# A change to a kernel

A Trainium2 kernel in Tile for eight cores. Each change is traced through the code before it is run; then its result is given, and at the end why.

## The inputs

From the reference program:

~~~python
kernel_name = 'mk_macaron_d1_jaxref_r4_55c593'
_drawn_inputs = setup_float32
def setup_float32(seed: int=0):
    np.random.seed(seed)
    _w = jnp.asarray
    def _L0_attn_setup():
        import jax, jax.numpy as jnp
        import numpy as np
        B, L, D = (4, 512, 512)
        E, N, DT, DC = (1024, 16, 128, 4)
        EPS = 1e-05
        key = jax.random.key(0)
        ks = jax.random.split(key, 12)
        s = lambda k, shape, scale: jax.random.normal(k, shape, jnp.float32) * scale
        return {'x': jax.random.normal(ks[0], (B, L, D), jnp.float32), 'norm_w': jnp.ones((D,), jnp.float32), 'W_skip': s(ks[1], (E, D), 0.02), 'W_in': s(ks[2], (E, D), 0.02), 'conv_w': s(ks[3], (E, 1, DC), 0.1), 'conv_b': jnp.zeros((E,), jnp.float32), 'Wd1': s(ks[4], (DT, E), 0.02), 'Wd2': s(ks[5], (E, DT), 0.02), 'bd2': jnp.zeros((E,), jnp.float32), 'WB': s(ks[6], (N, E), 0.02), 'WC': s(ks[7], (N, E), 0.02), 'A_log': s(ks[8], (E, N), 0.5), 'W_D': jnp.ones((E,), jnp.float32), 'W_out': s(ks[9], (D, E), 0.02)}
    _L0_attn_in = _L0_attn_setup()
    def _L0_ffn_setup():
        import jax, jax.numpy as jnp
        import numpy as np
        def _sparsify_2to4(h):
            B, S, I = h.shape
            g = h.reshape(B, S, I // 4, 4)
            a = jnp.abs(g)
            _, idx = jax.lax.top_k(a, 2)
            pos = jnp.arange(4)
            mask = (pos == idx[..., 0:1]) | (pos == idx[..., 1:2])
            return (g * mask.astype(g.dtype)).reshape(B, S, I)
        key = jax.random.key(0)
        k1, k2, k3, k4 = jax.random.split(key, 4)
        B, S, H, I = (4, 512, 512, 2048)
        x = jax.random.normal(k1, (B, S, H), dtype=jnp.float32)
        w_gate = jax.random.normal(k2, (H, I), dtype=jnp.float32) / np.sqrt(H)
        w_up = jax.random.normal(k3, (H, I), dtype=jnp.float32) / np.sqrt(H)
        w_down = jax.random.normal(k4, (I, H), dtype=jnp.float32) / np.sqrt(I)
        return {'x': x, 'w_gate': w_gate, 'w_up': w_up, 'w_down': w_down}
    _L0_ffn_in = _L0_ffn_setup()
    _d = {'L0_attn_x': _L0_attn_in['x'], 'L0_attn_norm_w': _L0_attn_in['norm_w'], 'L0_attn_W_skip': _L0_attn_in['W_skip'], 'L0_attn_W_in': _L0_attn_in['W_in'], 'L0_attn_conv_w': _L0_attn_in['conv_w'], 'L0_attn_conv_b': _L0_attn_in['conv_b'], 'L0_attn_Wd1': _L0_attn_in['Wd1'], 'L0_attn_Wd2': _L0_attn_in['Wd2'], 'L0_attn_bd2': _L0_attn_in['bd2'], 'L0_attn_WB': _L0_attn_in['WB'], 'L0_attn_WC': _L0_attn_in['WC'], 'L0_attn_A_log': _L0_attn_in['A_log'], 'L0_attn_W_D': _L0_attn_in['W_D'], 'L0_attn_W_out': _L0_attn_in['W_out'], 'L0_ffn_w_gate': _L0_ffn_in['w_gate'], 'L0_ffn_w_up': _L0_ffn_in['w_up'], 'L0_ffn_w_down': _L0_ffn_in['w_down']}
    _x0 = _d['L0_attn_x']
    _d['L0_attn_x'] = jax.random.normal(jax.random.fold_in(jax.random.key(0), 1), (8, 512, 512), dtype=_x0.dtype)
    del _x0
    return _d
def setup_float32(seed=0):
    import zlib
    import numpy as np
    out = dict(_drawn_inputs(seed))
    spreads = {'L0_attn_norm_w': (1.0, 0.2),
     'L0_attn_conv_b': (0.0, 0.1),
     'L0_attn_bd2': (0.0, 0.1),
     'L0_attn_W_D': (1.0, 0.2)}
    factors = {}
    for name, (base, spread) in spreads.items():
        noise = np.random.default_rng([zlib.crc32(name.encode()), seed]).standard_normal(out[name].shape)
        drawn = base * np.exp(spread * noise) if base else spread * noise
        out[name] = jnp.asarray(drawn.astype(out[name].dtype))
    for name, factor in factors.items():
        out[name] = (out[name] * factor).astype(out[name].dtype)
    return out
def setup_inputs():
    return {k: jnp.asarray(v).astype(jnp.bfloat16) for k, v in setup_float32(0).items()}
~~~

## The kernel

This version passes the check below.

~~~python
import contextlib
import concourse.bass as bass
import concourse.tile as tile
from concourse import mybir
A = mybir.AluOpType
F = mybir.ActivationFunctionType
BF = mybir.dt.bfloat16
F32 = mybir.dt.float32
F16 = mybir.dt.float16
U16 = mybir.dt.uint16
ENG = mybir.EngineType
P = 128
L, D, I, E, N, DT = 512, 512, 2048, 1024, 16, 128
H = L // 2
ET = E // P
HS = 16.0
EPS = 1e-5
NG = 4
S = H + 2
RESET = 1e25
def input_shard_spec():
    return {"L0_attn_x": (("core_a", "core_b", "hbm"), None, None)}
def kernel(tc, ins, outs):
    nc = tc.nc
    x = ins["L0_attn_x"]
    out = outs[0]
    with (
        tc.sbuf_pool(name="const", bufs=1, reuse_waits="tile") as cp,
        tc.sbuf_pool(name="wts", bufs=1, reuse_waits="tile") as wp,
        tc.sbuf_pool(name="res", bufs=1, reuse_waits="tile") as rp,
        contextlib.ExitStack() as early,
        tc.psum_pool(name="psb", bufs=1) as pp,
        tc.tile_pool(name="scr", bufs=1, space=bass.MemoryType.DRAM) as dp,
        tc.manual_schedule(engines={ENG.PE, ENG.Activation, ENG.DVE, ENG.Pool}),
    ):
        ep0 = early.enter_context(tc.sbuf_pool(name="early0", bufs=1, side="right", reuse_waits="tile"))
        x_sb = ep0.tile([P, 4, D], BF, name="x_sb")
        xr = x[0].rearrange("(m p two) d -> two m p d", two=2, p=P)
        for m in range(4):
            (nc.sync if m < 2 else nc.scalar).dma_start(out=x_sb[:, m, :], in_=xr[m // 2, m % 2])
        negA = cp.tile([P, ET, N], F32, name="negA")
        alog = cp.tile([P, ET, N], BF, name="alog")
        with nc.allow_non_contiguous_dma(reason="small parameter"):
            nc.scalar.dma_start(out=alog[:], in_=ins["L0_attn_A_log"].rearrange("(t p) n -> p t n", p=P))
        tiny = cp.tile([P, 4], F32, name="tiny")
        nc.vector.memset(tiny[:], 0.0)
        nc.scalar.activation(negA[:], alog[:], F.Exp)
        nc.scalar.activation(tiny[:, 1:2], tiny[:, 0:1], F.Silu)
        ident = cp.tile([P, P], BF, name="ident")
        nc.gpsimd.memset(ident[:], 0.0)
        nc.gpsimd.affine_select(
            out=ident[:], in_=ident[:], compare_op=A.not_equal, fill=1.0, base=0,
            pattern=[[-1, P]], channel_multiplier=1,
        )
        mhalf = cp.tile([P, 1], F32, name="mhalf")
        nc.gpsimd.memset(mhalf[:], -0.5)
        ones16 = cp.tile([N, P], BF, name="ones16")
        nc.gpsimd.memset(ones16[:], 1.0)
        warm = cp.tile([P, 512], BF, name="warm")
        nc.vector.memset(warm[:], 0.0)
        wg = [wp.tile([P, 4, 512], BF, name=f"wg{g}") for g in range(4)]
        wu = [wp.tile([P, 4, 512], BF, name=f"wu{g}") for g in range(4)]
        wd = wp.tile([P, 4, 4, D], BF, name="wd")
        wgr = ins["L0_ffn_w_gate"].rearrange("(p k) i -> p k i", k=4)
        wur = ins["L0_ffn_w_up"].rearrange("(p k) i -> p k i", k=4)
        for g in range(4):
            nc.sync.dma_start(out=wg[g][:], in_=wgr[:, :, g * 512 : (g + 1) * 512])
            nc.sync.dma_start(out=wu[g][:], in_=wur[:, :, g * 512 : (g + 1) * 512])
        praw = {}
        def params(name, shape, src):
            raw = cp.tile([P, *shape], BF, name=name + "_r")
            with nc.allow_non_contiguous_dma(reason="small parameter"):
                nc.sync.dma_start(out=raw[:], in_=src)
            t = cp.tile([P, *shape], F32, name=name)
            praw[name] = (t, raw)
            return t
        normw = params("normw", [4], ins["L0_attn_norm_w"].rearrange("(k p) -> p k", p=P))
        convw = params("convw", [ET, 4], ins["L0_attn_conv_w"].rearrange("(t p) o c -> p t (o c)", p=P))
        wD = params("wD", [ET], ins["L0_attn_W_D"].rearrange("(t p) -> p t", p=P))
        convb = params("convb", [ET], ins["L0_attn_conv_b"].rearrange("(t p) -> p t", p=P))
        bd2 = params("bd2", [ET], ins["L0_attn_bd2"].rearrange("(t p) -> p t", p=P))
        wdr = ins["L0_ffn_w_down"].rearrange("(g p k) h -> g p k h", g=4, p=P)
        for g in range(4):
            nc.sync.dma_start(out=wd[:, g, :, :], in_=wdr[g])
        WskT = ep0.tile([P, 4, E], BF, name="WskT")
        xT2 = ep0.tile([P, 4, L], BF, name="xT2")
        ep = early.enter_context(tc.sbuf_pool(name="early", bufs=1, side="right", reuse_waits="tile"))
        WinT = ep.tile([P, 4, E], BF, name="WinT")
        dgc = ep.tile([P, ET, 4, P], BF, name="dgc")
        WoT = wp.tile([P, ET, D], BF, name="WoT")
        Wd1T = wp.tile([P, ET, DT], BF, name="Wd1T")
        Wd2T = wp.tile([P, E], BF, name="Wd2T")
        WBCT = wp.tile([P, ET, 2 * N], BF, name="WBCT")
        dgD = wp.tile([P, ET, P], BF, name="dgD")
        for k in range(4):
            nc.sync.dma_start_transpose(out=WinT[:, k, :], in_=ins["L0_attn_W_in"][:, k * P : (k + 1) * P])
        for k in range(4):
            nc.sync.dma_start_transpose(out=WskT[:, k, :], in_=ins["L0_attn_W_skip"][:, k * P : (k + 1) * P])
        for t in range(ET):
            cs = slice(t * P, (t + 1) * P)
            nc.sync.dma_start_transpose(out=WBCT[:, t, 0:N], in_=ins["L0_attn_WB"][:, cs])
            nc.sync.dma_start_transpose(out=WBCT[:, t, N:], in_=ins["L0_attn_WC"][:, cs])
            nc.sync.dma_start_transpose(out=Wd1T[:, t, :], in_=ins["L0_attn_Wd1"][:, cs])
        nc.sync.dma_start_transpose(out=Wd2T[:], in_=ins["L0_attn_Wd2"][:, :])
        for t in range(ET):
            nc.sync.dma_start_transpose(out=WoT[:, t, :], in_=ins["L0_attn_W_out"][:, t * P : (t + 1) * P])
        x1 = rp.tile([P, 4, D], F32, name="x1")
        PT = {}
        for i in range(2):
            PT[6 + i] = pp.tile([P, 512], F32, name=f"B{i}")
        def wides(pool, pre, n):
            for i in range(n):
                PT[f"w{i}"] = pool.tile([P, 4, H], F32, name=f"{pre}w{i}")
        def banks(pool, pre, ids):
            for i in ids:
                PT[i] = pool.tile([P, 512], F32, name=f"{pre}b{i}")
        def wide(i):
            return PT[f"w{i}"][:]
        def bank(i):
            return PT[i][:]
        def ln_stats(src, sp, m, eps):
            mv = sp.tile([P, 2], F32, name="mv", tag="mv", bufs=4)
            r = sp.tile([P, 1], F32, name="r", tag="r", bufs=4)
            ve = sp.tile([P, 1], F32, name="ve", tag="ve", bufs=4)
            st = sp.tile([P, 6], F32, name="st", tag="st", bufs=4)
            nc.vector.bn_stats(st[:], src[:, m, :])
            nc.vector.bn_aggr(mv[:], st[:])
            nc.vector.tensor_scalar(ve[:], mv[:, 1:2], eps, None, A.add)
            nc.gpsimd.tensor_tensor(r[:], ve[:], mhalf[:], op=A.pow)
            return mv, r
        def ln_apply(src, dst, m, mvr):
            mv, r = mvr
            nc.vector.tensor_scalar(dst[:, m, :], src[:, m, :], mv[:, 0:1], r[:], A.subtract, A.mult)
        def pe_transpose(xln, b, m, strided):
            pt = bank(b).bitcast(BF)[:, 0 : 4 * P].rearrange("p (k c) -> p k c", k=4)
            for k in range(4):
                src = xln[:, m, k::4] if strided else xln[:, m, k * P : (k + 1) * P]
                nc.tensor.transpose(pt[:, k, :], src, ident[:])
            return pt
        def evac(pt, xT, m):
            nc.vector.tensor_copy(xT[:, :, m * P : (m + 1) * P], pt)
        rot = [0]
        def gu_mm(xT, g, c0, w):
            pts = []
            for w_ in (wg, wu):
                i = rot[0] % 3
                rot[0] += 1
                pt = wide(i)[:, :, 0:w]
                for kk in range(4):
                    for k in range(4):
                        nc.tensor.matmul(
                            pt[:, kk, :], w_[g][:, k, kk::4],
                            xT[:, k, c0 : c0 + w], start=k == 0, stop=k == 3,
                        )
                pts.append(pt)
            return pts
        def gu_post(fp, pts, hs, g, c0, w, fast):
            pg, pu = pts
            def tl(name, n, dt):
                return fp.tile([P, n, H], dt, name=name, tag=name, bufs=2)[:, :, 0:w]
            s = tl("s", 4, BF)
            nc.scalar.activation(s, pg, F.Silu)
            uv = tl("uv", 4, F16)
            nc.scalar.activation(uv, pu, F.Copy, scale=1.0 / HS)
            h = tl("h", 4, F16)
            nc.vector.tensor_tensor(h, uv, s, op=A.mult)
            key = tl("key", 4, U16)
            for kk in range(4):
                nc.vector.tensor_scalar(
                    key[:, kk, :], h[:, kk, :].bitcast(U16), 0x7FFC, 3 - kk, A.bitwise_and, A.bitwise_or
                )
            mx = tl("mx", 2, U16)
            mn = tl("mn", 2, U16)
            nc.vector.tensor_tensor(mx, key[:, 0:2, :], key[:, 2:4, :], op=A.max)
            nc.vector.tensor_tensor(mn, key[:, 0:2, :], key[:, 2:4, :], op=A.min)
            ta = tl("ta", 1, U16)
            tb = tl("tb", 1, U16)
            nc.vector.tensor_tensor(ta, mx[:, 0:1, :], mx[:, 1:2, :], op=A.min)
            nc.vector.tensor_tensor(tb, mn[:, 0:1, :], mn[:, 1:2, :], op=A.max)
            nc.vector.tensor_tensor(ta, ta, tb, op=A.max)
            mask = tl("mask", 4, F16)
            nc.vector.tensor_tensor(mask, key, ta.to_broadcast([P, 4, w]), op=A.is_ge)
            (nc.vector if fast else nc.gpsimd).tensor_tensor(hs[g][:, :, c0 : c0 + w], h, mask, op=A.mult)
        def gu(fp, xT, hs, g, c0, w, fast=False):
            gu_post(fp, gu_mm(xT, g, c0, w), hs, g, c0, w, fast)
        def down_mm(hs, m, b, gs):
            po = bank(b)
            for g in gs:
                for kk in range(4):
                    nc.tensor.matmul(
                        po, hs[g][:, kk, m * P : (m + 1) * P], wd[:, g, kk, :],
                        start=g == 0 and kk == 0, stop=g == 3 and kk == 3, skip_group_check=True,
                    )
            return po
        ALL = range(4)
        f1ps = contextlib.ExitStack()
        with tc.sbuf_pool(name="f1", bufs=1, reuse_waits="tile") as fp:
            p6 = f1ps.enter_context(tc.psum_pool(name="psf1", bufs=1, reuse_waits="tile"))
            wides(p6, "f", 3)
            for i in range(14):
                nc.tensor.matmul(bank(6), warm[:, 0:P], warm[:], start=True, stop=True)
            xln = fp.tile([P, 4, D], BF, name="xln")
            xT = fp.tile([P, 4, L], BF, name="xT")
            hs = [fp.tile([P, 4, L], F16, name=f"hs{g}") for g in range(4)]
            for hf in range(2):
                ms = (2 * hf, 2 * hf + 1)
                mvs = [ln_stats(x_sb, fp, m, EPS) for m in ms]
                for m, mvr in zip(ms, mvs):
                    ln_apply(x_sb, xln, m, mvr)
                for m in ms:
                    evac(pe_transpose(xln, 6 + (m + 1) % 2, m, True), xT, m)
            nc.vector.tensor_scalar(negA[:], negA[:], -1.0, -1e-22, A.mult, A.min)
            def mk_dgc(t):
                nc.gpsimd.tensor_tensor(
                    dgc[:, t], ident[:].unsqueeze(1).to_broadcast([P, 4, P]),
                    praw["convw"][1][:, t, :].unsqueeze(2).to_broadcast([P, 4, P]), op=A.mult,
                )
            for g in ALL:
                pts = gu_mm(xT, g, 0, H)
                if g == 2:
                    for t, raw in praw.values():
                        nc.gpsimd.tensor_copy(t[:], raw[:])
                    nc.gpsimd.tensor_scalar(normw[:], normw[:], (1.0 + EPS) ** -0.5, None, A.mult)
                if g >= 2:
                    for t in range(2 * (g - 2), 2 * (g - 1)):
                        mk_dgc(t)
                gu_post(fp, pts, hs, g, 0, H, False)
            for g in ALL:
                pts = gu_mm(xT, g, H, H)
                if g < 3:
                    for t in range(4 + g, 5 + g if g < 2 else 8):
                        mk_dgc(t)
                for W in (WinT, WskT):
                    nc.vector.tensor_scalar(W[:, g, :], W[:, g, :], normw[:, g : g + 1], None, A.mult)
                gu_post(fp, pts, hs, g, H, H, g == 3)
            xln2 = fp.tile([P, 4, D], BF, name="xln2")
            E2 = EPS * EPS / (1.0 + EPS)
            def evac_x1(m, po):
                nc.vector.scalar_tensor_tensor(x1[:, m, :], po, 0.5 * HS, x_sb[:, m, :], A.mult, A.add)
            po = [None] * 4
            po[0] = down_mm(hs, 0, 6, ALL)
            evac_x1(0, po[0])
            mv0 = ln_stats(x1, fp, 0, E2)
            po[1] = down_mm(hs, 1, 7, ALL)
            ln_apply(x1, xln2, 0, mv0)
            evac_x1(1, po[1])
            mv1 = ln_stats(x1, fp, 1, E2)
            f1ps.close()
            p6 = f1ps.enter_context(tc.psum_pool(name="psm1", bufs=1, reuse_waits="tile"))
            banks(p6, "m", range(6))
            def proj(t, cs):
                for k in range(4):
                    nc.tensor.matmul(
                        bank(2 + t % 4)[:, cs], WinT[:, k, t * P : (t + 1) * P], xT2[:, k, cs],
                        start=k == 0, stop=k == 3, skip_group_check=True,
                    )
            po[2] = down_mm(hs, 2, 0, ALL)
            ln_apply(x1, xln2, 1, mv1)
            evac(pe_transpose(xln2, 6, 0, False), xT2, 0)
            evac_x1(2, po[2])
            mv2 = ln_stats(x1, fp, 2, E2)
            evac(pe_transpose(xln2, 7, 1, False), xT2, 1)
            ln_apply(x1, xln2, 2, mv2)
            po[3] = down_mm(hs, 3, 1, ALL)
            evac_x1(3, po[3])
            mv3 = ln_stats(x1, fp, 3, E2)
            evac(pe_transpose(xln2, 6, 2, False), xT2, 2)
            ln_apply(x1, xln2, 3, mv3)
            for t in range(4):
                proj(t, slice(0, 3 * P))
            evac(pe_transpose(xln2, 7, 3, False), xT2, 3)
            for t in range(4):
                proj(t, slice(3 * P, L))
            nc.gpsimd.tensor_tensor(
                dgD[:], ident[:].unsqueeze(1).to_broadcast([P, ET, P]),
                praw["wD"][1][:].unsqueeze(2).to_broadcast([P, ET, P]), op=A.mult,
            )
        with tc.sbuf_pool(name="mam", bufs=1, reuse_waits="tile") as mp:
            u = mp.tile([P, ET, L], BF, name="u")
            gt = mp.tile([P, ET, L], BF, name="gt")
            dgB = mp.tile([P, 2, N, P], BF, name="dgB")
            dgE = mp.tile([P, 2, N // 2, P], BF, name="dgE")
            Bbc = mp.tile([P, N // 2, H], BF, name="Bbc")
            Cbc = mp.tile([P, N, 2, H], BF, name="Cbc")
            cbb = mp.tile([P, H], BF, name="cbb")
            dl = mp.tile([P, ET, 3, S], BF, name="dl")
            du = mp.tile([P, ET, L], BF, name="du")
            bt = mp.tile([P, 4, N], F32, name="bt")
            nc.gpsimd.memset(dl[:, :, 0, H:], 0.0)
            nc.gpsimd.memset(dl[:, :, 2, 1:2], RESET)
            with tc.sbuf_pool(name="m1", bufs=1, reuse_waits="tile") as sp:
                p1 = bank(0)
                pBC = bank(1)[0 : 2 * N, :]
                ups = {}
                def conv(t):
                    up = ups[t]
                    pc = bank(6 + t % 2).rearrange("p (a k) -> p a k", a=2)
                    nc.tensor.matmul(pc, dgc[:, t, 3, :], up[:, :, 2:], start=True, stop=False, skip_group_check=True)
                    taps = [
                        (0, 2, 1, 1), (0, 1, 0, 1), (0, 0, 1, 0),
                        (1, 2, 0, 2), (1, 1, 1, 1), (1, 0, 0, 1),
                    ]
                    for i, (oh, c, ih, off) in enumerate(taps):
                        nc.tensor.matmul(
                            pc[:, oh, :], dgc[:, t, c, :], up[:, ih, off : off + H],
                            start=False, stop=i == len(taps) - 1, skip_group_check=True,
                        )
                    nc.scalar.activation(u[:, t, :], bank(6 + t % 2), F.Silu, bias=convb[:, t : t + 1])
                def acc(t):
                    st, sp_ = t == 0, t == ET - 1
                    nc.tensor.matmul(pBC, WBCT[:, t, :], u[:, t, :], start=st, stop=sp_, skip_group_check=True)
                    nc.tensor.matmul(p1, Wd1T[:, t, :], u[:, t, :], start=st, stop=sp_, skip_group_check=True)
                for t in range(ET + 2):
                    if t < ET:
                        b = 2 + t % 4
                        if t >= 4:
                            proj(t, slice(0, L))
                        up = sp.tile([P, 2, H + 2], BF, name="up", tag="up", bufs=3)
                        ups[t] = up
                        nc.gpsimd.memset(up[:, :, 0:2], 0.0)
                        nc.vector.tensor_copy(up[:, :, 2:], bank(b).rearrange("p (a k) -> p a k", a=2))
                    if 0 <= t - 1 < ET:
                        conv(t - 1)
                    if 0 <= t - 2 < ET:
                        acc(t - 2)
                BC = sp.tile([2 * N, L], BF, name="BC")
                nc.vector.tensor_copy(BC[:], pBC)
                d1 = sp.tile([P, L], BF, name="d1")
                nc.scalar.activation(tiny[:, 2:3], tiny[:, 0:1], F.Softplus)
                nc.scalar.copy(d1[:], p1)
                scr = dp.tile([2 * N, L], BF, name="scr")
                nc.sync.dma_start(out=scr[:], in_=BC[:])
                C2 = sp.tile([N, H], BF, name="C2")
                for n0 in range(0, N, NG):
                    if n0 % (2 * NG) == 0:
                        nc.sync.dma_start(
                            out=Bbc[:, n0 // 2 : n0 // 2 + NG, :],
                            in_=scr[n0 : n0 + NG, 0:H].unsqueeze(0).to_broadcast([P, NG, H]),
                        )
                    if n0 == 0:
                        nc.sync.dma_start(out=C2[:], in_=scr[N:, 0:H])
                    for a_, c0 in ((1, H), (0, 1)):
                        nc.sync.dma_start(
                            out=Cbc[:, n0 : n0 + NG, a_, :],
                            in_=scr[N + n0 : N + n0 + NG, c0 : c0 + H].unsqueeze(0).to_broadcast([P, NG, H]),
                        )
                def skip_mm(i):
                    t, k = i // 4, i % 4
                    nc.tensor.matmul(
                        bank(2 + t % 4), WskT[:, k, t * P : (t + 1) * P], xT2[:, k, :],
                        start=k == 0, stop=k == 3, skip_group_check=True,
                    )
                    if k == 3:
                        nc.vector.tensor_copy(gt[:, t, :], bank(2 + t % 4))
                def delta(t):
                    pd = bank(6 + t % 2)
                    nc.tensor.matmul(pd, Wd2T[:, t * P : (t + 1) * P], d1[:], start=True, stop=True, skip_group_check=True)
                    flat = dl[:, t].rearrange("p a s -> p (a s)")
                    dv = flat[:, 0 : 2 * (S + 1)].rearrange("p (a s) -> p a s", s=S + 1)[:, :, 0:H]
                    nc.scalar.activation(dv, pd.rearrange("p (a k) -> p a k", a=2), F.Softplus, bias=bd2[:, t : t + 1])
                    nc.gpsimd.tensor_tensor(dl[:, t, 2, 2 : H + 1], dl[:, t, 0, 1:H], dl[:, t, 1, 2 : H + 1], op=A.add)
                    nc.vector.tensor_tensor(
                        du[:, t, :].rearrange("p (a k) -> p a k", a=2), dv,
                        u[:, t, :].rearrange("p (a k) -> p a k", a=2), op=A.mult,
                    )
                def mk_dgB(lb, n0):
                    for n in range(n0, n0 + NG):
                        nc.vector.tensor_scalar(dgB[:, lb, n, :], ident[:], bt[:, 2 + lb, n : n + 1], None, A.mult)
                si = 0
                for _ in range(2):
                    skip_mm(si)
                    si += 1
                for t in range(ET):
                    delta(t)
                    if t == 0:
                        ptb = bank(0).bitcast(BF)[:, 0 : 4 * N].rearrange("p (a n) -> p a n", a=4)
                        for lb in range(4):
                            nc.tensor.transpose(ptb[:, lb, :], BC[0:N, lb * P : (lb + 1) * P], ident[0:N, 0:N])
                        nc.vector.tensor_copy(bt[:], ptb)
                        for lb in range(2):
                            mk_dgB(lb, 0)
                    if t >= 1:
                        for _ in range(2):
                            skip_mm(si)
                            si += 1
                cbs = sp.tile([N, H], BF, name="cbs")
                nc.vector.tensor_tensor(cbs[:], BC[0:N, 0:H], C2[:], op=A.mult)
                nc.tensor.matmul(bank(1)[:, 0:H], ones16[:], cbs[:], start=True, stop=True, skip_group_check=True)
                nc.vector.tensor_copy(cbb[:], bank(1)[:, 0:H])
                for c in range(2):
                    for lb in range(2):
                        nc.gpsimd.tensor_tensor(
                            dgE[:, lb, c * NG : (c + 1) * NG, :], ident[:].unsqueeze(1).to_broadcast([P, NG, P]),
                            bt[:, lb, (2 * c + 1) * NG : (2 * c + 2) * NG].unsqueeze(2).to_broadcast([P, NG, P]), op=A.mult,
                        )
                while si < 4 * ET:
                    skip_mm(si)
                    si += 1
                for n0 in range(NG, N, NG):
                    for lb in range(2):
                        mk_dgB(lb, n0)
            f1ps.close()
            early.close()
            with (
                tc.sbuf_pool(name="m3z", bufs=1, side="right", reuse_waits="tile") as zp,
                tc.sbuf_pool(name="m3", bufs=1, side="right", reuse_waits="tile") as sp,
            ):
                pyps = contextlib.ExitStack()
                pyp = pyps.enter_context(tc.psum_pool(name="pspy", bufs=1, reuse_waits="tile"))
                banks(pyp, "y", range(2))
                pbps = contextlib.ExitStack()
                wides(pbps.enter_context(tc.psum_pool(name="pspb", bufs=1, reuse_waits="tile")), "p", 2)
                GPT = N // NG
                G = ET * GPT
                at, bet, qt, pbt_, ht, wt, zt, pyt, dut = {}, {}, {}, {}, {}, {}, {}, {}, {}
                def s_exp(g):
                    t, n0 = g // GPT, (g % GPT) * NG
                    a = at[g] = sp.tile([P, 3, NG, H], F16, name="a", tag="a", bufs=4)
                    for j in range(NG):
                        nc.scalar.activation(a[:, :, j, :], dl[:, t, :, 1 : H + 1], F.Exp, scale=negA[:, t, n0 + j : n0 + j + 1])
                def s_be(g, part):
                    t, n0 = g // GPT, (g % GPT) * NG
                    c = n0 // (2 * NG)
                    if part == 0:
                        bet[g] = sp.tile([P, NG, H], BF, name="be", tag="be", bufs=3)
                    b = bet[g]
                    if n0 % (2 * NG) == 0:
                        if part == 0:
                            nc.gpsimd.tensor_tensor(
                                b[:], Bbc[:, c * NG : (c + 1) * NG, :],
                                du[:, t, 0:H].unsqueeze(1).to_broadcast([P, NG, H]), op=A.mult,
                            )
                        return
                    pe_ = bank(6 + part).rearrange("p (n k) -> p n k", n=2)
                    for lb in range(2):
                        nc.tensor.matmul(
                            pe_[:, :, lb * P : (lb + 1) * P], dut[t][:, lb, :],
                            dgE[:, lb, c * NG + 2 * part : c * NG + 2 * part + 2, :],
                            start=lb == 0, stop=True, skip_group_check=True,
                        )
                    nc.scalar.copy(b[:, 2 * part : 2 * part + 2, :], pe_)
                def s_tr(t):
                    ptr = bank(6).bitcast(BF)[:, 0:L].rearrange("p (a k) -> p a k", a=4)
                    for lb in range(4):
                        nc.tensor.transpose(ptr[:, lb, :], du[:, t, lb * P : (lb + 1) * P], ident[:])
                    dut[t] = sp.tile([P, 4, P], BF, name="duT", tag="duT", bufs=2)
                    nc.vector.tensor_copy(dut[t][:], ptr)
                    v = sp.tile([P, H], BF, name="v", tag="v", bufs=2)
                    nc.vector.tensor_tensor(v[:], du[:, t, 0:H], cbb[:], op=A.mult)
                    py = pyt[t] = bank(t % 2)
                    nc.tensor.matmul(py, dgD[:, t, :], u[:, t, :], start=True, stop=False, skip_group_check=True)
                    nc.tensor.matmul(py[:, 0:H], ident[:], v[:], start=False, stop=False, skip_group_check=True)
                def s_q(g):
                    t, n0 = g // GPT, (g % GPT) * NG
                    q = qt[g] = sp.tile([P, NG, H], BF, name="q", tag="q", bufs=2)
                    nc.vector.tensor_tensor(q[:], at[g][:, 1], bet[g][:], op=A.mult)
                    pb = pbt_[g] = wide(g % 2)
                    for j in range(0, NG, 2):
                        for lb in range(2):
                            nc.tensor.matmul(
                                pb[:, j : j + 2, lb * P : (lb + 1) * P], dut[t][:, 2 + lb, :],
                                dgB[:, lb, n0 + j : n0 + j + 2, :], start=lb == 0, stop=False, skip_group_check=True,
                            )
                    for j in range(0, NG, 2):
                        nc.tensor.matmul(pb[:, j : j + 2, :], ident[:], q[:, j : j + 2, :], start=False, stop=True, skip_group_check=True)
                def s_scan(g):
                    t, n0 = g // GPT, (g % GPT) * NG
                    a = at[g]
                    h = ht[g] = zp.tile([P, NG, H], BF, name="h", tag="hh", bufs=2)
                    nc.vector.tensor_tensor_scan(
                        h[:].rearrange("p n k -> p (n k)"), a[:, 2].rearrange("p n k -> p (n k)"),
                        pbt_[g].rearrange("p n k -> p (n k)"), 0.0, A.mult, A.add,
                    )
                    w = wt[g] = zp.tile([P, NG, H], BF, name="w", tag="w", bufs=2)
                    z = zt[g] = zp.tile([P, NG, 2, H], BF, name="z", tag="z", bufs=4)
                    nc.vector.tensor_tensor(w[:], a[:, 0], h[:], op=A.mult)
                    if g == G - 1:
                        s_ze(g, nc.vector)
                    if not zo_pool(g):
                        s_zo(g, nc.vector)
                def zo_pool(g):
                    return g < G - 2 and g % 4 == (1 if g % 8 < 4 else 3) or g % 8 == 5 and g < G - 2
                def s_zo(g, eng):
                    t, n0 = g // GPT, (g % GPT) * NG
                    eng.tensor_tensor(zt[g][:, :, 1, :], ht[g][:], Cbc[:, n0 : n0 + NG, 1, :], op=A.mult)
                def s_ze(g, eng):
                    t, n0 = g // GPT, (g % GPT) * NG
                    eng.tensor_tensor(zt[g][:, :, 0, :], wt[g][:], Cbc[:, n0 : n0 + NG, 0, :], op=A.mult)
                def s_acc(g):
                    t, n0 = g // GPT, (g % GPT) * NG
                    py, z = pyt[t], zt[g]
                    for j in range(NG):
                        last = n0 + j == N - 1
                        nc.tensor.matmul(py[:, 1:H], ident[:], z[:, j, 0, 0 : H - 1], start=False, stop=False, skip_group_check=True)
                        nc.tensor.matmul(py[:, H:], ident[:], z[:, j, 1, :], start=False, stop=last, skip_group_check=True)
                def s_out(t):
                    for hf in range(2):
                        cs = slice(hf * H, (hf + 1) * H)
                        nc.vector.tensor_tensor(gt[:, t, cs], pyt[t][:, cs], gt[:, t, cs], op=A.mult)
                def outproj(m, ts):
                    for t in ts:
                        nc.tensor.matmul(
                            bank(2 + m), gt[:, t, m * P : (m + 1) * P], WoT[:, t, :],
                            start=t == 0, stop=t == ET - 1, skip_group_check=True,
                        )
                def ok(g):
                    return 0 <= g < G
                for i in range(-4, G + 5):
                    if i == -4:
                        s_tr(0)
                    if ok(i + 2):
                        s_be(i + 2, 0)
                    if ok(i + 3):
                        s_exp(i + 3)
                    if i == 2:
                        nc.scalar.activation(gt[:], gt[:], F.Silu)
                    if ok(i - 1) and i - 1 != G - 1:
                        s_ze(i - 1, nc.gpsimd)
                        if zo_pool(i - 1):
                            s_zo(i - 1, nc.gpsimd)
                    if ok(i + 1):
                        s_q(i + 1)
                    if ok(i + 2):
                        s_be(i + 2, 1)
                    if ok(i):
                        s_scan(i)
                    if ok(i + 4) and i + 4 > 0 and (i + 4) % GPT == 0:
                        s_tr((i + 4) // GPT)
                    if i == G + 2:
                        pbps.close()
                        banks(pyps.enter_context(tc.psum_pool(name="pspo", bufs=1, reuse_waits="tile")), "o", range(2, 6))
                        for m in range(2):
                            outproj(m, range(ET - 1))
                    if ok(i - 3):
                        s_acc(i - 3)
                    if i == G + 2:
                        for m in range(2, 4):
                            outproj(m, range(ET - 1))
                    if ok(i - 4) and (i - 4) % GPT == GPT - 1:
                        s_out((i - 4) // GPT)
                for m in range(4):
                    outproj(m, [ET - 1])
        with (
            tc.sbuf_pool(name="gath", bufs=1, reuse_waits="tile") as gp,
            tc.sbuf_pool(name="f2", bufs=1, reuse_waits="tile") as fp,
        ):
            mine = gp.tile([P, 4, D], BF, name="mine")
            every = [gp.tile([P, 8, D], BF, name=f"every{m}") for m in range(4)]
            xln = fp.tile([P, 4, D], BF, name="xlnb")
            xT = fp.tile([P, 4, L], BF, name="xTb")
            hs = [fp.tile([P, 4, L], F16, name=f"hsb{g}") for g in range(4)]
            mvs = {}
            for m in range(4):
                nc.vector.tensor_tensor(x1[:, m, :], bank(2 + m), x1[:, m, :], op=A.add)
                mvs[m] = ln_stats(x1, fp, m, EPS)
                if m % 2:
                    for q_ in (m - 1, m):
                        ln_apply(x1, xln, q_, mvs[q_])
                        evac(pe_transpose(xln, 6 + q_ % 2, q_, True), xT, q_)
            pyps.close()
            f2ps = contextlib.ExitStack()
            wides(f2ps.enter_context(tc.psum_pool(name="psf2", bufs=1, reuse_waits="tile")), "g", 3)
            rot[0] = 0
            with tc.collective(replica_groups=[list(range(8))], shared_outs=[e[:] for e in every], sems=4) as cc:
                orr = out.rearrange("r (m p two) d -> two m p r d", two=2, p=P)
                def finish(m, po):
                    nc.vector.scalar_tensor_tensor(mine[:, m, :], po, 0.5 * HS, x1[:, m, :], A.mult, A.add)
                    inc = cc.remote_dma_broadcast_einops(every[m][:], mine[:, m, :], remote_sem=cc.sems[m], repeat="R p f -> S p R f")
                    cc.wait_inc(cc.sems[m], inc, acquire=[every[m][:]])
                    nc.sync.dma_start(out=orr[m // 2, m % 2], in_=every[m][:])
                for g in ALL:
                    gu(fp, xT, hs, g, 0, H)
                for g in ALL:
                    gu(fp, xT, hs, g, H, P, fast=True)
                    if g >= 2:
                        finish(g - 2, down_mm(hs, g - 2, 6 + g % 2, ALL))
                for g in ALL:
                    gu(fp, xT, hs, g, H + P, P, fast=True)
                    if g == 2:
                        po = down_mm(hs, 2, 6, ALL)
                    if g == 3:
                        finish(2, po)
                down_mm(hs, 3, 7, range(3))
                finish(3, down_mm(hs, 3, 7, [3]))
            f2ps.close()
~~~

## The check

Each version is built for the chip and then run in the instruction-level simulator with its race detector on. The run must end, and the outputs must be finite and agree with the reference within bounds. A version can fail by a data race, a semaphore race, a deadlock, NaN or inf, wrong values, a read of memory that it has not written, or a refusal by the build. The simulator fills memory that was never written with NaN and refuses most reads of bytes that still belong to an earlier tile. Tile gives a tile its slot at its first write; tiles of one tag take their slots in the order in which the code first writes them, while other ready work may be reordered; a deadlock over slots is found when the kernel is built.

## Change 1, to the kernel above

~~~diff
--- before.py
+++ after.py
@@ -88,9 +88,9 @@
         WinT = ep.tile([P, 4, E], BF, name="WinT")
         dgc = ep.tile([P, ET, 4, P], BF, name="dgc")
         WoT = wp.tile([P, ET, D], BF, name="WoT")
-        Wd1T = wp.tile([P, ET, DT], BF, name="Wd1T")
-        Wd2T = wp.tile([P, E], BF, name="Wd2T")
-        WBCT = wp.tile([P, ET, 2 * N], BF, name="WBCT")
+        Wd1T = ep.tile([P, ET, DT], BF, name="Wd1T")
+        Wd2T = ep.tile([P, E], BF, name="Wd2T")
+        WBCT = ep.tile([P, ET, 2 * N], BF, name="WBCT")
         dgD = wp.tile([P, ET, P], BF, name="dgD")
         for k in range(4):
             nc.sync.dma_start_transpose(out=WinT[:, k, :], in_=ins["L0_attn_W_in"][:, k * P : (k + 1) * P])
@@ -412,7 +412,7 @@
                 wides(pbps.enter_context(tc.psum_pool(name="pspb", bufs=1, reuse_waits="tile")), "p", 2)
                 GPT = N // NG
                 G = ET * GPT
-                at, bet, qt, pbt_, ht, wt, zt, pyt, dut = {}, {}, {}, {}, {}, {}, {}, {}, {}
+                at, bet, qt, pbt_, ht, wt, zt, pyt, dut, vt, tht = ({} for _ in range(11))
                 def s_exp(g):
                     t, n0 = g // GPT, (g % GPT) * NG
                     a = at[g] = sp.tile([P, 3, NG, H], F16, name="a", tag="a", bufs=4)
@@ -422,7 +422,7 @@
                     t, n0 = g // GPT, (g % GPT) * NG
                     c = n0 // (2 * NG)
                     if part == 0:
-                        bet[g] = sp.tile([P, NG, H], BF, name="be", tag="be", bufs=3)
+                        bet[g] = sp.tile([P, NG, H], BF, name="be", tag="be", bufs=4)
                     b = bet[g]
                     if n0 % (2 * NG) == 0:
                         if part == 0:
@@ -447,9 +447,11 @@
                     nc.vector.tensor_copy(dut[t][:], ptr)
                     v = sp.tile([P, H], BF, name="v", tag="v", bufs=2)
                     nc.vector.tensor_tensor(v[:], du[:, t, 0:H], cbb[:], op=A.mult)
+                    vt[t] = v
+                def s_py(t):
                     py = pyt[t] = bank(t % 2)
                     nc.tensor.matmul(py, dgD[:, t, :], u[:, t, :], start=True, stop=False, skip_group_check=True)
-                    nc.tensor.matmul(py[:, 0:H], ident[:], v[:], start=False, stop=False, skip_group_check=True)
+                    nc.tensor.matmul(py[:, 0:H], ident[:], vt[t][:], start=False, stop=False, skip_group_check=True)
                 def s_q(g):
                     t, n0 = g // GPT, (g % GPT) * NG
                     q = qt[g] = sp.tile([P, NG, H], BF, name="q", tag="q", bufs=2)
@@ -472,7 +474,7 @@
                         pbt_[g].rearrange("p n k -> p (n k)"), 0.0, A.mult, A.add,
                     )
                     w = wt[g] = zp.tile([P, NG, H], BF, name="w", tag="w", bufs=2)
-                    z = zt[g] = zp.tile([P, NG, 2, H], BF, name="z", tag="z", bufs=4)
+                    z = zt[g] = zp.tile([P, NG, 2, H], BF, name="z", tag="z", bufs=5)
                     nc.vector.tensor_tensor(w[:], a[:, 0], h[:], op=A.mult)
                     if g == G - 1:
                         s_ze(g, nc.vector)
@@ -493,10 +495,15 @@
                         last = n0 + j == N - 1
                         nc.tensor.matmul(py[:, 1:H], ident[:], z[:, j, 0, 0 : H - 1], start=False, stop=False, skip_group_check=True)
                         nc.tensor.matmul(py[:, H:], ident[:], z[:, j, 1, :], start=False, stop=last, skip_group_check=True)
+                def s_tanh(t):
+                    th = tht[t] = sp.tile([P, L], BF, name="th", tag="th", bufs=1)
+                    nc.scalar.activation(th[:], gt[:, t, :], F.Tanh, scale=0.5)
                 def s_out(t):
                     for hf in range(2):
                         cs = slice(hf * H, (hf + 1) * H)
-                        nc.vector.tensor_tensor(gt[:, t, cs], pyt[t][:, cs], gt[:, t, cs], op=A.mult)
+                        th = tht[t][:, cs]
+                        nc.vector.scalar_tensor_tensor(th, th, 1.0, pyt[t][:, cs], A.add, A.mult)
+                        nc.vector.tensor_tensor(gt[:, t, cs], th, gt[:, t, cs], op=A.mult)
                 def outproj(m, ts):
                     for t in ts:
                         nc.tensor.matmul(
@@ -505,39 +512,41 @@
                         )
                 def ok(g):
                     return 0 <= g < G
-                for i in range(-4, G + 5):
+                LAG = 4
+                for i in range(-4, G + LAG + 2):
                     if i == -4:
                         s_tr(0)
-                    if ok(i + 2):
-                        s_be(i + 2, 0)
                     if ok(i + 3):
+                        s_be(i + 3, 0)
                         s_exp(i + 3)
-                    if i == 2:
-                        nc.scalar.activation(gt[:], gt[:], F.Silu)
                     if ok(i - 1) and i - 1 != G - 1:
                         s_ze(i - 1, nc.gpsimd)
                         if zo_pool(i - 1):
                             s_zo(i - 1, nc.gpsimd)
                     if ok(i + 1):
                         s_q(i + 1)
-                    if ok(i + 2):
-                        s_be(i + 2, 1)
+                    if ok(i + 3):
+                        s_be(i + 3, 1)
                     if ok(i):
                         s_scan(i)
+                        if i % GPT == GPT - 2:
+                            s_tanh(i // GPT)
                     if ok(i + 4) and i + 4 > 0 and (i + 4) % GPT == 0:
                         s_tr((i + 4) // GPT)
-                    if i == G + 2:
+                    if i == G + LAG - 1:
                         pbps.close()
                         banks(pyps.enter_context(tc.psum_pool(name="pspo", bufs=1, reuse_waits="tile")), "o", range(2, 6))
                         for m in range(2):
                             outproj(m, range(ET - 1))
-                    if ok(i - 3):
-                        s_acc(i - 3)
-                    if i == G + 2:
+                    if ok(i - LAG):
+                        if (i - LAG) % GPT == 0:
+                            s_py((i - LAG) // GPT)
+                        s_acc(i - LAG)
+                    if i == G + LAG - 1:
                         for m in range(2, 4):
                             outproj(m, range(ET - 1))
-                    if ok(i - 4) and (i - 4) % GPT == GPT - 1:
-                        s_out((i - 4) // GPT)
+                    if ok(i - LAG - 1) and (i - LAG - 1) % GPT == GPT - 1:
+                        s_out((i - LAG - 1) // GPT)
                 for m in range(4):
                     outproj(m, [ET - 1])
         with (
@@ -551,7 +560,7 @@
             hs = [fp.tile([P, 4, L], F16, name=f"hsb{g}") for g in range(4)]
             mvs = {}
             for m in range(4):
-                nc.vector.tensor_tensor(x1[:, m, :], bank(2 + m), x1[:, m, :], op=A.add)
+                nc.vector.scalar_tensor_tensor(x1[:, m, :], bank(2 + m), 0.5, x1[:, m, :], A.mult, A.add)
                 mvs[m] = ln_stats(x1, fp, m, EPS)
                 if m % 2:
                     for q_ in (m - 1, m):
~~~

### Trace

**Step 1. The hunks.**
- H1: `Wd1T`, `Wd2T`, `WBCT` move from `wp` to `ep`, the right-side pool closed by `early.close()`.
- H2: dictionaries `vt`, `tht` are added.
- H3: tag `be` goes from 3 to 4 slots.
- H4: the two opening matmuls into `bank(t % 2)` move from `s_tr` to a new `s_py`; `v` is kept in `vt`.
- H5: tag `z` goes from 4 to 5 slots.
- H6: new `s_tanh` writes tag `th` (`bufs=1`, [P, 512] bf16); `s_out` gets a `scalar_tensor_tensor`.
- H7: `s_be` runs at i+3, the whole-tile Silu is removed, `s_acc` at i−4, `s_out` at i−5, `s_tanh` at i%4 == 2, the `pspo` switch at i = 35.
- H8: the residual add scales `bank(2 + m)` by 0.5.

**Step 2. H1, lifetime.** `WBCT` and `Wd1T` are last read in `acc(t)`, `Wd2T` in `delta(t)`. All sit in the `m1` block, before `early.close()`. Nothing later names them. The 2048 + 2048 + 512 = 4608 bytes per partition change pool, so early-phase totals are unchanged.

**Step 3. Arithmetic.** silu(g) = g·sigmoid(g) = 0.5·g·(1 + tanh(g/2)). `th` = tanh(0.5·gt). `s_out` forms (th + 1)·py, then multiplies by raw `gt`, which gives 2·silu(g)·py. `outproj` is linear, and H8 applies the 0.5. The result matches. `s_tanh(t)` reads `gt[:, t, :]`, written by `skip_mm` earlier, before `s_out(t)` overwrites it. The new `scalar_tensor_tensor` has one PSUM input, an immediate scalar and an SBUF output, all from partition 0. The Trainium skill, "PSUM — Partial Sum Buffer", allows a VectorE instruction one PSUM tensor input, which holds here and in H8.

**Step 4. `s_be` earlier.** G = 32, GPT = 4. The PE path runs when `n0 % 8 != 0`, so for odd g, and reads `dut[t]`.
- g = 1: part 0 at i = −2; `s_tr(0)` ran at i = −4.
- g = 4t+1: called at i = 4t−2; `s_tr(t)` runs at i = 4t−4.
- `duT` (2 slots): `dut[t]` is last read by `s_q(4t+3)` at i = 4t+2; `dut[t+2]` is written at i = 4t+4. Closed.
- `be`: g is written at i = g−3 and read by `s_q(g)` at i = g−1. Three are live against four slots.
- Bank 6: `s_be` part 0 on odd g falls on even i, as does `s_tr`. At i = 4, `s_be(7,0)` writes bank 6 and ScalarE copies out, then `s_tr(2)` writes the same tile `B0`. One tile, so the reuse is a tracked dependency, with the reader emitted first.

**Step 5. `s_py` and `v`.** `s_py(t)` runs at i = 4t+4, just before `s_acc(4t)`, so its `start=True` opens the group. The prior user of that bank, `s_out(t−2)`, ran at i = 4(t−2)+8 = 4t. Closed.
Is `v` with 2 slots enough? v[t] is written at i = 4t−4 and read at i = 4t+4. v[t+2] is written by `s_tr(t+2)` at i = 4t+4, emitted before `s_py(t)` in that iteration. At i = 4: the VectorE write of v[2] needs v[0]'s slot, freed by the PE matmul in `s_py(0)`. That matmul follows the transposes of `s_tr(2)` on PE. It needs v[0], `dgD`, `u`, `ident` and bank 0, none of which is produced by VectorE work after v[2]. The wait is on a later-emitted instruction of another engine with no return edge, so no cycle forms here.

**Step 6. `z`.** z[g] is first written at i = g or g+1 and read by `s_acc(g)` at i = g+4. At i = g+4 `s_scan` may write z[g+4] before `s_acc(g)`: five live, five slots. Closed by `bufs=5`.

**Step 7. `th` with one slot.** `s_tanh(t)` runs at i = 4t+2. `s_out(t)` needs (i−5) = 4t+3, so i = 4t+8.
- i = 2: th[0] takes the only slot.
- i = 6: `s_tanh(1)` writes th[1] and needs that slot.
- i = 8: `s_out(0)` makes the last accesses of th[0].

So tanh(1) on ScalarE waits for VectorE work emitted two iterations later. Does that work depend on ScalarE instructions behind tanh(1)? The kernel runs under `tc.manual_schedule(engines={ENG.PE, ENG.Activation, ENG.DVE, ENG.Pool})`. Its implementation is not printed; by its name and the hand-interleaved loop, each listed engine keeps the written order. The Trainium skill, "PSUM — Partial Sum Buffer", states that ScalarE and VectorE queues are strict FIFO.

**Step 8. Searching for the return edge.** ScalarE after tanh(1):
- i = 6: nothing further.
- i = 7: `s_be(10,0)` is on GpSimd; `s_exp(10)` writes a[10].
- i = 8: `s_be(11,0)` copy, `s_exp(11)`, `s_be(11,1)` copy.

VectorE up to `s_out(0)`:
- i = 7: `s_q(8)`, `s_scan(7)`. They need a[8], be[8], a[7], from i ≤ 5.
- i = 8: `s_q(9)` needs a[9] and be[9], written at i = 6 before tanh(1). `s_scan(8)` needs a[8].
- i = 8: `s_tr(3)` has `nc.vector.tensor_copy(dut[t][:], ptr)`, which waits for the PE transposes into bank 6.

Those transposes overwrite `bank(6)`. Earlier in i = 8, `s_be(11,0)` (n0 = 12, c = 1, PE path) wrote `pe_ = bank(6 + part)` = bank 6, and `nc.scalar.copy(b[:, 0:2, :], pe_)` reads it. The transposes must wait for that copy, and the copy is queued on ScalarE behind tanh(1).

**Step 9. The cycle.** tanh(1) waits for th[0]'s slot. That slot waits for `s_out(0)` on VectorE. `s_out(0)` is queued behind the `dut[3]` copy. The copy waits for the `s_tr(3)` transposes. They wait for the ScalarE copy of `s_be(11,0)`, which is queued behind tanh(1). A second path exists on PE: `s_out(0)` needs `s_acc(3)` from i = 7, which is clear, so the bank 6 path is the one that closes the loop. The same shape recurs for each t up to 4, the last `s_tr` being t = 7 at i = 24.

**Step 10. Tail.** `pbps.close()` comes at i = 35, after the last `s_scan(31)` at i = 31. `outproj(m, range(7))` needs `s_out(6)` at i = 32. `s_acc(31)` runs at 35, `s_out(7)` at 36, and the range ends at 37. In order.

**Step 11. Space in the scan phase.** Added: `be` 2048, `z` 4096, `th` 1024, in all 7168 bytes; freed: 4608. Net growth is 2560 bytes. In bytes: `wts` 59392, `x1` 8192, `mam` 66080 (8192·3 + 8192 + 4096 + 4096 + 16384 + 512 + 12384 + 256 sums to 70496, which corrects the first figure), `m3` 24576 + 8192 + 2048 + 1024 + 4096 + 1024 = 40960, `m3z` 4096 + 4096 + 20480 = 28672, `const` about 3000. The total is about 210700, under the roughly 212992 usable that the Trainium skill, "SBUF — State Buffer", gives as 208 KiB. It fits by about 2 KiB; a refusal is possible through padding but not shown.

**Step 12. Weighing.** Values, operands and the other tags close. The single `th` slot is written again at i = 6 while its last reader comes at i = 8, and steps 8 and 9 close a cycle through bank 6 under the written engine order. The forecast is a slot deadlock found at build, ranked above a possible refusal for space.

Verdict before the run: it deadlocks (chance of passing: 10 in 100).

### Result

The version deadlocked.

~~~text
concourse.bass_interp.DeadlockException: Deadlock detected!
Tile th_1490 (needed by I-1491, InstActivation from kernel.py::500) is waiting for a slot of tag 'th' (without tag= or offset=, a tile's tag is its name) of pool 'm3' (bufs=1); all of that tag's slots are held by th_1364.
If the tiles on a line above must be live at the same time, raise bufs= for their tag or give some of them another tag.
Core 0, ins I-1503, InstActivation from kernel.py::420 deadlocked waiting for instruction I-1491, InstActivation from kernel.py::500 to start in instruction I-1503
Core 0, ins I-1504, InstActivation from kernel.py::420 deadlocked waiting for instruction I-1503, InstActivation from kernel.py::420 to start in instruction I-1504
Core 0, ins I-1505, InstActivation from kernel.py::420 deadlocked waiting for instruction I-1504, InstActivation from kernel.py::420 to start in instruction I-1505
Core 0, ins I-1532, InstTensorCopy from kernel.py::441 deadlocked waiting for instruction I-1506, InstActivation from kernel.py::420 to start in instruction I-1532
Core 0, ins I-1534, InstActivation from kernel.py::420 deadlocked waiting for instruction I-1532, InstTensorCopy from kernel.py::441 to start in instruction I-1534
Core 0, ins I-1536, InstActivation from kernel.py::420 deadlocked waiting 
~~~

## Trying a fix

Step 9 found this cycle: `th_1490`, wanted by I-1491 (line 500, `s_tanh`), waits for `th_1364`. I-1503 to I-1506 are exps (line 420), I-1532 the bank copy (line 441); the message is cut a little further on, at I-1536. Each tanh must follow the previous `s_out`; delaying it costs no space.

~~~diff
--- before.py
+++ after.py
@@ -530,6 +530,6 @@
                     if ok(i):
                         s_scan(i)
-                        if i % GPT == GPT - 2:
-                            s_tanh(i // GPT)
+                    if ok(i - LAG) and (i - LAG) % GPT == GPT - 2:
+                        s_tanh((i - LAG) // GPT)
                     if ok(i + 4) and i + 4 > 0 and (i + 4) % GPT == 0:
                         s_tr((i + 4) // GPT)
~~~

`s_tanh(t)` now comes at i = 4t+6, after `s_out(t-1)` at 4t+4 and before `s_out(t)` at 4t+8, so one `th` slot suffices. The last call is at i = 34, inside the loop. Space stays near 210528 bytes. The remaining risks are that space total, and `v`, whose third write waits for the later-emitted `s_py(0)`; neither shows a fault in the code, so a pass is likely. Chance of passing: 86 in 100.

The patched version passed the check.

The run confirms that the later `s_tanh` and one `th` slot go together, and that space and `v` pass; the patched version was not run on a chip. The patch cures the fault. It gives up tanh lead: two iterations before `s_out(t)`, not six. "Each tanh must follow the previous `s_out`" holds only for one slot, and there only for the order in which they run: a tanh may be written ahead of that `s_out` if the `s_out` depends on nothing queued behind the tanh; by the code a second slot, `bufs=2` in `s_tanh`, would also mend it for 1024 bytes, since `s_tanh(t)` at i = 4t+2 would then wait only for `s_out(t-2)` at i = 4t.

## Why change 1 failed

A tile's first write waits until a slot of its tag is free, and under `tc.manual_schedule` what is queued behind that write on a listed engine waits too. Both halves come from the message. Under that order, where no other slot of the tag comes free, the slot may be freed by an instruction written later only if that instruction depends on nothing behind the waiting write.

The kernel before the change had no `th`; it ran one in-place Silu on `gt`, which asked for no slot.

On a chip. The build stops while the instructions are being ordered, so no program exists and nothing reaches a chip.

The trace in hindsight. Step 7 found the single slot; steps 8 and 9 closed the cycle. The message shows its ScalarE half as far as the bank 6 copy; the way back through the transposes and VectorE rests on the code.

Step 9, "recurs for each t up to 4", holds: `s_out(t)` at i = 4t+8 meets `s_tr(t+3)`, and the last one, `s_tr(7)` at i = 24, gives t = 4. Step 11's first figure for `mam`, 66080, is corrected to 70496 in the step itself and the total uses that.

Step 7 took the written order under `manual_schedule` from the name; the message agrees for ScalarE. Step 11 estimated `const`. The patched version passes with the same tile sizes and slot counts and the same `v` tag, which settles the space doubt and bears out step 5 for the check.

To carry over. When a change adds a tagged tile to a hand-pipelined loop under `manual_schedule`, write down the trip of its first write and the trip of its last read, and count how many tiles of the tag are live at once against `bufs`. If a write needs a slot that a later-written reader frees, check whether that reader depends on anything queued behind the write.
